# A change to a kernel

A Trainium2 kernel in Tile for eight cores. Each change is traced through the code before it is run; then its result is given, and at the end why.

## The inputs

From the reference program:

~~~python
kernel_name = 'mk_xattn_ffn_d1_seqx_r8_085450'
~~~

The reference program's inputs, by name, type and shape, before any split over the cores:

~~~text
x: bfloat16 [4, 256, 256]
ctx_1024: bfloat16 [4, 256, 128]
L0_xattn_in_proj_w: bfloat16 [256, 128]
L0_xattn_conv_w: bfloat16 [256, 1, 4]
L0_xattn_conv_b: bfloat16 [256]
L0_xattn_x_proj_w: bfloat16 [40, 256]
L0_xattn_dt_proj_w: bfloat16 [256, 8]
L0_xattn_dt_proj_b: bfloat16 [256]
L0_xattn_A_log: bfloat16 [256, 16]
L0_xattn_D: bfloat16 [256]
L0_ffn_router_w: bfloat16 [64, 256]
L0_ffn_w_gate: bfloat16 [64, 128, 256]
L0_ffn_w_up: bfloat16 [64, 128, 256]
L0_ffn_w_down: bfloat16 [64, 256, 128]
~~~

## The kernel

This version passes the check below.

~~~python
import ml_dtypes
import numpy as np
import concourse.bass as bass
from concourse import mybir
from concourse.masks import make_identity
from concourse.libnrt import PhysicalAddress, get_dma_mask_from_physical, logical_to_physical_core_id
ACT = mybir.ActivationFunctionType
OP = mybir.AluOpType
BF = mybir.dt.bfloat16
F32 = mybir.dt.float32
I32 = mybir.dt.int32
ENG = mybir.EngineType
CAP = 32
PIECES = (((0, 128),), ((0, 48), (48, 48), (96, 32)))
def input_shard_spec():
    ab = ("core_a", "core_b")
    return {
        "x": (ab, None, None),
        "ctx_1024": (ab, None, None),
        "L0_xattn_dt_proj_w": ("hbm", None),
        "L0_xattn_dt_proj_b": ("hbm",),
        "L0_xattn_A_log": ("hbm", None),
        "L0_xattn_D": ("hbm",),
    }
def route(arm, rank):
    dst = logical_to_physical_core_id(arm.logical - arm.logical % 8 + rank)
    return PhysicalAddress.from_phys(dst), get_dma_mask_from_physical(int(arm) % 128, dst)
def kernel(tc, ins, outs):
    nc = tc.nc
    V, S, G, T = nc.vector, nc.scalar, nc.gpsimd, nc.tensor
    out = outs[0]
    pid = nc.vector.partition_id()
    half = pid % 2
    other = 1 - half
    bf = lambda a: np.ascontiguousarray(a, dtype=np.float32).astype(ml_dtypes.bfloat16)
    eye = np.eye(128, dtype=np.float32)
    c_exp = nc.inline_tensor(bf(np.repeat(eye, 16, axis=1)), name="c_exp")
    pp = np.arange(128)
    cc_ = np.zeros((128, 137), np.float32)
    cc_[:, 136] = pp % 32 + 1
    cc_[:, 0:128] = pp[:, None] < pp[None, :]
    cc_[:, 128:136] = (pp[:, None] // 16) == np.arange(8)[None, :]
    c_cst = nc.inline_tensor(bf(cc_), name="c_cst")
    c_iot = nc.inline_tensor(bf(np.tile(np.repeat(np.arange(CAP) + 1.0, 8)[None, :], (128, 1))), name="c_iot")
    with tc.manual_schedule(
        engines={ENG.Activation, ENG.DVE, ENG.PE, ENG.Pool}
    ), tc.sbuf_pool(name="cst", bufs=1) as P, tc.sbuf_pool(name="wrk", bufs=2) as W, tc.psum_pool(
        name="ps", bufs=2
    ) as PS:
        def sb(shape, dt, name):
            return P.tile(shape, dt, name=name)
        def bank(tag, dt=F32, bufs=None):
            return PS.tile([128, 512 if dt == F32 else 1024], dt, name=tag, tag=tag, bufs=bufs)
        cst = sb([128, 137], BF, "cst")
        iot_ = sb([128, 256], BF, "iot")
        ctx = sb([128, 2, 128], BF, "ctx")
        inw = sb([128, 2, 128], BF, "inw")
        xp2 = sb([128, 2, 256], BF, "xp2")
        xr = sb([128, 256], BF, "xr")
        cw = sb([128, 2, 4], BF, "cw")
        cbias = sb([128, 2], BF, "cbias")
        xp = sb([40, 256], BF, "xp")
        dtw = sb([128, 8], BF, "dtw")
        dtb = sb([128, 1], BF, "dtb")
        alog = sb([128, 16], BF, "alog")
        dsk = sb([128, 1], BF, "dsk")
        E = sb([128, 2048], BF, "E")
        rw = sb([64, 256], BF, "rw")
        wgn = sb([128, 8, 256], BF, "wgn")
        wun = sb([128, 8, 256], BF, "wun")
        wdn = sb([128, 2, 8, 128], BF, "wdn")
        slot = sb([128, 1], F32, "slot")
        idb = sb([128, 128], BF, "idb")
        idf = sb([128, 128], F32, "idf")
        ldg = nc.gpsimd.dma_start
        ld = nc.sync.dma_start
        ldg = nc.gpsimd.dma_start
        ldg(out=ctx[:], in_=ins["ctx_1024"][0].rearrange("(c p) d -> p c d", p=128))
        make_identity(nc, idb[:])
        idn = idb[:]
        ones = sb([128, 1], BF, "ones")
        G.memset(ones[:], 1.0)
        tri = cst[:, 0:128]
        s8 = cst[:, 128:136]
        iot = iot_[:].rearrange("p (s e) -> p s e", e=8)
        zero = sb([128, 512], BF, "zero")
        V.memset(zero[:], 0.0)
        def warm(n, cols=512):
            dum = PS.tile([128, 512], F32, name="dum", tag="D", bufs=1)
            for _ in range(n):
                T.matmul(dum[:, 0:cols], zero[:, 0:128], zero[:, 0:cols], start=True, stop=True)
        scr = sb([128, 16], BF, "scr")
        V.memset(scr[:, bass.ds(half, 1)], 0.0)
        V.memset(scr[:, bass.ds(other, 1)], 0.0)
        warm(4)
        hT = sb([128, 259], BF, "hT")
        G.memset(hT[:, 0:3], 0.0)
        ldg(out=cbias[:], in_=ins["L0_xattn_conv_b"].rearrange("(c p) -> p c", p=128), allow_slow_non_contiguous=True)
        ldg(out=dtb[:], in_=ins["L0_xattn_dt_proj_b"].rearrange("(p o) -> p o", o=1))
        ldg(out=dsk[:], in_=ins["L0_xattn_D"].rearrange("(p o) -> p o", o=1))
        ld(out=cw[:], in_=ins["L0_xattn_conv_w"].rearrange("(c p) o k -> p c (o k)", p=128))
        ld(out=inw[:], in_=ins["L0_xattn_in_proj_w"].rearrange("(c p) d -> p c d", p=128))
        ld(out=alog[:], in_=ins["L0_xattn_A_log"][:, :])
        ld(out=dtw[:], in_=ins["L0_xattn_dt_proj_w"][:, :])
        ld(out=xp[:], in_=ins["L0_xattn_x_proj_w"][:, :])
        ld(out=rw[:], in_=ins["L0_ffn_router_w"][:, :])
        ld(out=xp2[:], in_=ins["x"][0].rearrange("(s p) d -> p s d", s=2))
        ld(out=E[:], in_=c_exp[:])
        ld(out=cst[:], in_=c_cst[:])
        ld(out=iot_[:], in_=c_iot[:])
        own = bass.ds(nc.sync.partition_id() * 8, 8)
        ld(out=wgn[:], in_=ins["L0_ffn_w_gate"][own].rearrange("e i h -> i e h"))
        ld(out=wun[:], in_=ins["L0_ffn_w_up"][own].rearrange("e i h -> i e h"))
        for c in range(2):
            ld(out=wdn[:, c], in_=ins["L0_ffn_w_down"][own, c * 128 : c * 128 + 128, :].rearrange("e p i -> p e i"))
        yg = [sb([128, 128], BF, f"yg{c}") for c in range(2)]
        yr = sb([128, 128], BF, "yr")
        xnb = sb([128, 256], BF, "xnb")
        xna = sb([128, 8, 256], BF, "xna")
        pk = sb([128, 192], BF, "pk")
        pkr = sb([128, 192], BF, "pkr")
        G.memset(pk[:, 128:192], 0.0)
        by_kind = lambda t: t[:, 0:128].rearrange("p (s k e) -> p k s e", k=2, e=8)
        pcs = [by_kind(pk)[:, c] for c in range(2)]
        pcr = sb([128, 8, 8], BF, "pcr")
        pkT = sb([128, 128], BF, "pkT")
        ptr = nc.dram_tensor("ptr", [16, 8, 128], BF)
        rept = sb([128, 2, 2, 8, 128], BF, "rept")
        part, rp = ([[sb([128, 8, w], BF, f"{nm}{th}{o}") for o, w in PIECES[th]] for th in range(2)] for nm in ("part", "rp"))
        fin = [[sb([128, w], BF, f"fin{th}{o}") for o, w in PIECES[th]] for th in range(2)]
        fina = [sb([128, 8, 128], BF, f"fina{th}") for th in range(2)]
        eps = sb([128, 1], F32, "eps")
        G.memset(eps[:], 1e-5)
        make_identity(nc, idf[:])
        NDA = 5
        dA = [sb([128, 2, 256], F32, f"dA{k}") for k in range(NDA)]
        for k in range(NDA):
            G.memset(dA[k][:, :, 0:1], 0.0)
        for th in range(2):
            G.memset(fina[th][:], 0.0)
        with tc.collective(
            replica_groups=[list(range(8))],
            shared_outs=[yr[:], xna[:], pcr[:], ptr[:], *[t[:] for t in rp[0] + rp[1]], pkr[:], *[t[:] for t in fina]],
            sems=14,
        ) as cc:
            s_y, s_x0, s_x1, s_p, s_c, s_s, *s_rf = cc.sems
            s_r, s_f = ((v[:1], v[1:]) for v in (s_rf[:4], s_rf[4:]))
            def send(dst, src_of, sem, rank_of):
                for arm in tc.SwitchCoreId([ENG.Pool], n=128):
                    r = arm.logical % 8
                    to = rank_of(r)
                    if to is not None:
                        pa, mask = route(arm, to)
                        cc.remote_dma(dst(r), src_of(r), remote_sem=sem, pid=pa.pnc, routing_id=pa.rid, dma_engine_mask=mask)
            dgD = sb([128, 128], BF, "dgD")
            S.preload_act_table_set("natural_log_exp_and_others")
            aneg = sb([128, 16], BF, "aneg")
            aexp = sb([128, 16], F32, "aexp")
            S.activation(aexp[:], alog[:], ACT.Exp)
            S.activation(aneg[:], aexp[:], ACT.Copy, scale=-1.0)
            S.preload_act_table_set("silu_and_others")
            dg = [sb([128, 4, 128], BF, f"dg{c}") for c in range(2)]
            for c in range(2):
                for k in range(4):
                    V.tensor_scalar(out=dg[c][:, k], in0=idn, scalar1=cw[:, c, k : k + 1], scalar2=None, op0=OP.mult)
            wk = sb([128, 2, 4, 128], BF, "wk")
            px = [bank("B"), bank("B")]
            pw = [bank("A"), bank("A")]
            ph = bank("T", BF)
            pt = bank("T", BF)
            dwT = sb([8, 128], BF, "dwT")
            warm(5, 128)
            T.matmul(pw[0][:], inw[:, 0], dg[0][:].rearrange("p k e -> p (k e)"), start=True, stop=True)
            for c in range(2):
                T.transpose(ph[:, c * 128 : c * 128 + 128], ctx[:, c], idn)
            T.matmul(pw[1][:], inw[:, 1], dg[1][:].rearrange("p k e -> p (k e)"), start=True, stop=True)
            T.transpose(pt[0:8, 128:256], dtw[:], idn)
            for k in range(0, 4, 2):
                V.tensor_copy(out=wk[:, 0, k : k + 2].rearrange("p k e -> p (k e)"), in_=pw[0][:, k * 128 : k * 128 + 256])
                if k == 0:
                    V.tensor_copy(out=hT[:, 3:259], in_=ph[:, 0:256])
            S.activation(wk[:, 1].rearrange("p k e -> p (k e)"), pw[1][:], ACT.Copy)
            V.tensor_copy(out=dwT[:], in_=pt[0:8, 128:256])
            EA = sb([128, 2048], BF, "EA")
            def ea(eng, lo, hi):
                eng.tensor_tensor(
                    out=EA[:, lo * 16 : hi * 16].rearrange("p (d n) -> p d n", n=16),
                    in0=E[:, lo * 16 : hi * 16].rearrange("p (d n) -> p d n", n=16),
                    in1=aneg[:].unsqueeze(1).to_broadcast([128, hi - lo, 16]),
                    op=OP.mult,
                )
            ea(G, 32, 128)
            for c in range(2):
                for k in range(4):
                    T.matmul(px[c][:, 0:256], wk[:, c, k], hT[:, k : k + 256], start=k == 0, stop=k == 3)
            pm = bank("A")
            for c in range(2):
                T.matmul(pm[:, c * 128 : c * 128 + 128], xp[0:8, c * 128 : c * 128 + 128], dwT[:], start=True, stop=True)
            for j in range(2):
                T.transpose(pt[:, j * 40 : j * 40 + 40], xp[:, j * 128 : j * 128 + 128], idn[0:40, 0:40])
            rst = sb([64, 6], F32, "rst")
            rmv = sb([64, 2], F32, "rmv")
            V.bn_stats(out=rst[:], in_=rw[:])
            V.bn_aggr(out=rmv[:], in_=rst[:])
            rwc = sb([64, 256], F32, "rwc")
            for c, h in enumerate((half, other)):
                V.tensor_scalar(
                    out=rwc[:, c * 128 : c * 128 + 128], in0=rw[:, bass.ds(h * 128, 128)], scalar1=rmv[:, 0:1], scalar2=None,
                    op0=OP.subtract,
                )
            zst = sb([128, 6], F32, "zst")
            mvz = sb([128, 2], F32, "zmv")
            rsz = sb([128, 1], F32, "rsz")
            V.bn_stats(out=zst[:], in_=xp2[:, bass.ds(half, 1), :].rearrange("p s d -> p (s d)"))
            mT = sb([128, 2, 128], BF, "mT")
            V.tensor_copy(out=mT[:].rearrange("p c d -> p (c d)"), in_=pm[:, 0:256])
            lB = sb([128, 2, 2, 8, 16], BF, "lB")
            for j in range(2):
                V.tensor_copy(
                    out=lB[:, j],
                    in_=pt[:, 0:80].rearrange("p (c m) -> p c m", c=2)[:, :, 8 + 16 * j : 24 + 16 * j].unsqueeze(2).to_broadcast([128, 2, 8, 16]),
                )
            V.tensor_copy(out=xr[:], in_=xp2[:, bass.ds(half, 1), :].rearrange("p s d -> p (s d)"))
            u = sb([128, 2, 256], BF, "u")
            for c in range(2):
                S.activation(u[:, c], px[c][:, 0:256], ACT.Silu, bias=cbias[:, c : c + 1])
            S.preload_act_table_set("natural_log_exp_and_others")
            pd = bank("A")
            for c in range(2):
                T.matmul(pd[:, 0:256], mT[:, c], u[:, c], start=c == 0, stop=c == 1)
            pbc = bank("B")
            for j in range(2):
                for c in range(2):
                    T.matmul(
                        pbc[:, j * 256 : j * 256 + 256], lB[:, j, c].rearrange("p r n -> p (r n)"), u[:, c],
                        start=c == 0, stop=c == 1,
                    )
            warm(2, 256)
            sa = sb([128, 256], F32, "sa")
            dt = sb([128, 256], BF, "dt")
            dtu = sb([128, 256], BF, "dtu")
            BC = sb([128, 2, 256], BF, "BC")
            uo = sb([128, 256], BF, "uo")
            ts = slice(0, 128), slice(128, 256)
            for t in ts:
                V.tensor_scalar(out=sa[:, t], in0=pd[:, t], scalar1=dtb[:], scalar2=30.0, op0=OP.add, op1=OP.min)
            for t in ts:
                S.activation(sa[:, t], sa[:, t], ACT.Exp)
            V.tensor_copy(out=BC[:, 0], in_=pbc[:, 0:256])
            V.tensor_copy(out=uo[:], in_=u[:, bass.ds(half, 1), :].rearrange("p a l -> p (a l)"))
            for t in ts:
                S.activation(sa[:, t], sa[:, t], ACT.Ln, bias=1.0)
            ea(V, 0, 32)
            for t in ts:
                V.scalar_tensor_tensor(out=dt[:, t], in0=pd[:, t], scalar=dtb[:], in1=sa[:, t], op0=OP.add, op1=OP.max)
            for t in ts:
                V.tensor_tensor(out=dtu[:, t], in0=dt[:, t], in1=uo[:, t], op=OP.mult)
            S.activation(BC[:, 1], pbc[:, 256:512], ACT.Copy)
            dskf = sb([128, 1], F32, "dskf")
            S.activation(dskf[:], dsk[:], ACT.Copy)
            S.activation(dgD[:], idn, ACT.Copy, scale=dskf[:])
            V.bn_aggr(out=mvz[:], in_=zst[:])
            szT = sb([128, 256], BF, "szT")
            wgT = sb([128, 2, 8, 128], BF, "wgT")
            wuT = sb([128, 2, 8, 128], BF, "wuT")
            wdT = sb([128, 8, 256], BF, "wdT")
            def tr_gu(src, dst, kc, es, eng=None):
                p = bank("T", BF)
                n = len(es)
                for k, e in enumerate(es):
                    T.transpose(p[:, k * 128 : k * 128 + 128], src[:, e, kc * 128 : kc * 128 + 128], idn)
                to = dst[:, kc, es[0] : es[0] + n].rearrange("p e i -> p (e i)"), p[:, 0 : n * 128]
                if eng is None:
                    return to
                evict(*to, eng)
            def tr_d(q):
                p = bank("T", BF)
                for k in range(4):
                    for hc in range(2):
                        T.transpose(p[:, k * 256 + hc * 128 : k * 256 + hc * 128 + 128], wdn[:, hc, 4 * q + k], idn)
                return wdT[:, 4 * q : 4 * q + 4].rearrange("p e h -> p (e h)"), p[:]
            def evict(dst, src, eng):
                if eng == "S":
                    S.activation(dst, src, ACT.Copy)
                else:
                    V.tensor_copy(out=dst, in_=src)
            NCH = 8
            yps = PS.tile([128, 2, 128], F32, name="yps", tag="Y", bufs=1)
            state = {}
            bb = BC[:, 0:1, :].to_broadcast([128, 2, 256])
            def grow(w, ch, d, p, ks=(0, 1)):
                for k in ks:
                    g = 2 * ch + k
                    T.matmul(p[:, k * 256 : k * 256 + 256], w[:, g * 128 : g * 128 + 128], d[:], start=True, stop=True)
            def decay(ch, pa, ks=slice(0, 2)):
                S.activation(dA[ch % NDA][:, ks, 1:256], pa[:].rearrange("p (k l) -> p k l", k=2)[:, ks, 1:256], ACT.Exp)
            def inject(ch, pu):
                dU = W.tile([128, 2, 256], BF, name="dU", bufs=3)
                S.activation(dU[:].rearrange("p k l -> p (k l)"), pu[:], ACT.Copy)
                G.tensor_tensor(out=state[ch][1][:], in0=dU[:], in1=bb, op=OP.mult)
            def begin(ch):
                state[ch] = [dA[ch % NDA], W.tile([128, 2, 256], BF, name="db", bufs=5)]
            def front(ch, tag="B"):
                begin(ch)
                pa = bank("A")
                pu = bank(tag)
                grow(E, ch, dtu, pu)
                grow(EA, ch, dt, pa)
                inject(ch, pu)
                decay(ch, pa)
            def scan_part(ch, st, ks):
                da, db = state[ch]
                V.tensor_tensor_scan(
                    out=st[:, ks].rearrange("p k l -> p (k l)"), data0=da[:, ks].rearrange("p k l -> p (k l)"),
                    data1=db[:, ks].rearrange("p k l -> p (k l)"), initial=0.0, op0=OP.mult, op1=OP.add,
                )
            def scan(ch):
                st = W.tile([128, 2, 256], BF, name="st", bufs=5)
                scan_part(ch, st, slice(0, 2))
                state[ch] = st
            def start():
                begin(0)
                begin(1)
                pa = bank("A"), bank("A")
                pu = bank("B"), bank("T")
                grow(EA, 0, dt, pa[0])
                grow(E, 0, dtu, pu[0], (0,))
                pu1 = bank("B")
                grow(E, 1, dtu, pu1)
                grow(E, 0, dtu, pu[1], (1,))
                grow(EA, 1, dt, pa[1])
                decay(0, pa[0], slice(0, 1))
                inject(1, pu1)
                decay(0, pa[0], slice(1, 2))
                decay(1, pa[1])
                st = W.tile([128, 2, 256], BF, name="st", bufs=5)
                for k in range(2):
                    V.tensor_tensor(out=state[0][1][:, k], in0=pu[k][:, k * 256 : k * 256 + 256], in1=BC[:, 0], op=OP.mult)
                for k in range(2):
                    scan_part(0, st, slice(k, k + 1))
                state[0] = st
            def back(ch, eng):
                m = W.tile([128, 2, 256], BF, name="m", bufs=4)
                eng.tensor_tensor(out=m[:], in0=state[ch][:], in1=BC[:, 1:2, :].to_broadcast([128, 2, 256]), op=OP.mult)
                state[ch] = m
            def back_mm(ch, last=False):
                m = state[ch]
                for k in range(2):
                    g = 2 * ch + k
                    for h in range(2):
                        T.matmul(
                            yps[:, h, 8 * g : 8 * g + 8], m[:, k, h * 128 : h * 128 + 128], s8,
                            start=False, stop=last and k == 1, skip_group_check=True,
                        )
            gz = sb([128, 256], F32, "gz")
            xc = sb([128, 256], F32, "xc")
            nm = sb([128, 1], F32, "nm")
            sz = sb([128, 256], BF, "sz")
            nmz = sb([128, 1], F32, "nmz")
            nrs = sb([128, 1], F32, "nrs")
            lrs = sb([128, 1], F32, "lrs")
            lo, hi = [0, 1, 2, 3], [4, 5, 6, 7]
            start()
            front(2, "T")
            front(3)
            warm(1)
            scan(1)
            front(4)
            warm(1)
            for h in range(2):
                T.matmul(yps[:, h], uo[:, h * 128 : h * 128 + 128], dgD[:], start=h == 0, stop=False, skip_group_check=True)
            scan(2)
            back(0, V)
            front(5)
            warm(1)
            scan(3)
            back(1, V)
            front(6)
            back_mm(0)
            warm(1)
            S.activation(lrs[:], mvz[:, 1:2], ACT.Ln, bias=eps[:])
            S.activation(rsz[:], lrs[:], ACT.Exp, scale=-0.5)
            S.activation(nmz[:], rsz[:], ACT.Copy, scale=mvz[:, 0:1])
            S.activation(lrs[:], lrs[:], ACT.Copy, scale=-0.5)
            S.activation(nrs[:], rsz[:], ACT.Copy, scale=-1.0)
            scan(4)
            back(2, V)
            back(3, G)
            front(7)
            back_mm(1)
            S.activation(nm[:], mvz[:, 0:1], ACT.Copy, scale=-1.0)
            S.activation(gz[:], xr[:], ACT.Exp, bias=nmz[:], scale=nrs[:])
            S.activation(xc[:], xr[:], ACT.Identity, bias=nm[:])
            S.activation(gz[:], gz[:], ACT.Ln, bias=1.0)
            S.activation(gz[:], gz[:], ACT.Exp, bias=lrs[:], scale=-1.0)
            tr_gu(wgn, wgT, 0, lo, "S")
            warm(1)
            scan(5)
            back_mm(2)
            warm(1)
            tr_gu(wgn, wgT, 0, hi, "S")
            warm(1)
            scan(6)
            back(4, V)
            back(5, G)
            back_mm(3)
            warm(4)
            tr_gu(wgn, wgT, 1, lo, "S")
            back_mm(4)
            warm(1)
            G.tensor_tensor(out=sz[:], in0=xc[:], in1=gz[:], op=OP.mult)
            G.tensor_copy(out=slot[:], in_=cst[:, 136:137])
            scan(7)
            back(6, V)
            prw = bank("A")
            for c in range(2):
                T.transpose(prw[:, c * 64 : c * 64 + 64], rwc[:, c * 128 : c * 128 + 128], idf[0:64, 0:64])
            rwT = sb([128, 2, 64], F32, "rwT")
            S.activation(rwT[:].rearrange("p c e -> p (c e)"), prw[:, 0:128], ACT.Copy)
            back_mm(5)
            psz = bank("A", BF)
            for h in range(2):
                T.transpose(psz[:, h * 128 : h * 128 + 128], sz[:, h * 128 : h * 128 + 128], idn)
            S.activation(szT[:], psz[:, 0:256], ACT.Copy)
            back_mm(6)
            back(7, V)
            back_mm(7, True)
            tr_gu(wgn, wgT, 1, hi, "S")
            tr_gu(wun, wuT, 0, list(range(8)), "S")
            warm(1)
            for c, h in ((1, other), (0, half)):
                V.tensor_tensor(
                    out=yg[c][:], in0=yps[:, bass.ds(h, 1), :].rearrange("p a d -> p (a d)"), in1=szT[:, bass.ds(h * 128, 128)], op=OP.mult
                )
            send(lambda r: yr[:], lambda r: yg[1][:], s_y, lambda r: r ^ 1)
            cc.wait_inc(s_y, 16, acquire=[yr[:]])
            xh = sb([128, 2, 128], F32, "xh")
            pxn = [bank("B"), bank("B")]
            st2 = sb([128, 2, 6], F32, "st2")
            x1T = sb([128, 2, 128], F32, "x1T")
            plg = PS.tile([128, 512], F32, name="plg", tag="Y", bufs=1)
            def resid(c):
                y = yr if c else yg[0]
                V.tensor_tensor(out=xh[:, c], in0=xr[:, bass.ds((other if c else half) * 128, 128)], in1=y[:], op=OP.add)
                T.transpose(pxn[c][:, 0:128], xh[:, c], idf[:])
            resid(0)
            pwu = bank("T", BF)
            def tr_wu1(es):
                for e in es:
                    T.transpose(pwu[:, e * 128 : e * 128 + 128], wun[:, e, 128:256], idn)
            tr_wu1(lo)
            V.bn_stats(out=st2[:, 0], in_=xh[:, 0])
            resid(1)
            tr_wu1(hi)
            V.tensor_copy(out=x1T[:, 0], in_=pxn[0][:, 0:128])
            T.matmul(plg[:, 0:64], x1T[:, 0], rwT[:, 0], start=True, stop=False)
            V.bn_stats(out=st2[:, 1], in_=xh[:, 1])
            mv2 = sb([128, 2], F32, "mv2")
            rs2 = sb([128, 1], F32, "rs2")
            V.bn_aggr(out=mv2[:], in_=st2[:].rearrange("p c s -> p (c s)"))
            S.activation(x1T[:, 1], pxn[1][:, 0:128], ACT.Copy)
            S.activation(rs2[:], mv2[:, 1:2], ACT.Ln, bias=eps[:])
            S.activation(rs2[:], rs2[:], ACT.Exp, scale=-0.5)
            T.matmul(plg[:, 0:64], x1T[:, 1], rwT[:, 1], start=False, stop=True)
            lg = plg[:, 0:64]
            wd0 = tr_d(0)
            S.activation(wuT[:, 1].rearrange("p e i -> p (e i)"), pwu[:], ACT.Copy)
            m8 = sb([128, 8], F32, "m8")
            rep = sb([128, 64], F32, "rep")
            sel = sb([128, 64], BF, "sel")
            nmx = sb([128, 1], F32, "nmx")
            def normal(c):
                V.tensor_scalar(
                    out=xnb[:, c * 128 : c * 128 + 128], in0=xh[:, c], scalar1=mv2[:, 0:1], scalar2=rs2[:], op0=OP.subtract, op1=OP.mult
                )
            def spread(c):
                cc.remote_dma_broadcast_einops(
                    xna[:, :, c * 128 : c * 128 + 128], xnb[:, c * 128 : c * 128 + 128], remote_sem=(s_x0, s_x1)[c], repeat="R t h -> S t R h"
                )
            V.max(out=m8[:], in_=lg)
            normal(0)
            spread(0)
            V.match_replace(out=rep[:], in_to_replace=m8[:], in_values=lg, imm_value=-3.0e38)
            V.tensor_tensor(out=sel[:], in0=rep[:], in1=lg, op=OP.not_equal)
            ppos = bank("A")
            T.matmul(ppos[:, 0:64], tri, sel[:], start=True, stop=True)
            V.scalar_tensor_tensor(out=nmx[:], in0=m8[:, 0:1], scalar=-1.0, in1=rs2[:], op0=OP.mult, op1=OP.mult)
            normal(1)
            V.scalar_tensor_tensor(
                out=pcs[0], in0=ppos[:, 0:64].rearrange("p (s e) -> p s e", e=8), scalar=1.0,
                in1=sel[:].rearrange("p (s e) -> p s e", e=8), op0=OP.add, op1=OP.mult,
            )
            cc.remote_dma_broadcast_einops(pcr[:], pcs[0], remote_sem=s_p, rearrange="R t S e -> S t R e")
            spread(1)
            pcn = bank("A")
            T.matmul(pcn[0:1, 0:64], ones[:], sel[:], start=True, stop=True)
            ex = sb([128, 64], F32, "ex")
            sm = sb([128, 1], F32, "sm")
            S.activation(ex[:], lg, ACT.Exp, bias=nmx[:], scale=rs2[:], accum_out=sm[:])
            S.preload_act_table_set("silu_and_others")
            evict(*wd0, "V")
            V.reciprocal(out=sm[:], in_=sm[:])
            V.scalar_tensor_tensor(
                out=pcs[1], in0=ex[:].rearrange("p (s e) -> p s e", e=8), scalar=sm[:],
                in1=sel[:].rearrange("p (s e) -> p s e", e=8), op0=OP.mult, op1=OP.mult,
            )
            wd1 = tr_d(1)
            warm(1)
            ppk = bank("A", BF)
            T.transpose(ppk[:, 0:128], pk[:, 0:128], idn)
            S.activation(pkT[:], ppk[:, 0:128], ACT.Copy)
            S.activation(pk[0:1, 128:192], pcn[0:1, 0:64], ACT.Copy)
            cc.remote_dma_broadcast_einops(ptr[:], pkT[:], remote_sem=s_c, rearrange="R (S m) t -> S m R t")
            warm(1)
            cc.wait_inc(s_p, 16, acquire=[pcr[:]])
            cc.wait_inc(s_x0, 16, acquire=[xna[:, :, 0:128]])
            cc.wait_inc(s_x1, 16, acquire=[xna[:, :, 128:256]])
            oh = sb([128, 8, CAP, 8], BF, "oh")
            xg = sb([128, 2, 2, 8, 4, CAP], BF, "xg")
            hm = sb([128, 2, 8, 4, CAP], BF, "hm")
            pwT = sb([128, 2, 8, 128], BF, "pwT")
            def onehot(r0, r1):
                rs = slice(r0, r1, 2)
                n = len(range(r0, r1, 2))
                V.tensor_tensor(
                    out=oh[:, rs], in0=iot.unsqueeze(1).to_broadcast([128, n, CAP, 8]),
                    in1=pcr[:, rs].unsqueeze(2).to_broadcast([128, n, CAP, 8]), op=OP.is_equal,
                )
            pgs = {}
            def gather_mm(k, kcs=(0, 1)):
                r = 2 * (k % 4) + k // 4
                if k not in pgs:
                    pgs[k] = bank("BABATYDB"[k], bufs=1 if k in (5, 6) else None)
                for c in kcs:
                    kc = c ^ r % 2
                    T.matmul(
                        pgs[k][:, kc * 256 : kc * 256 + 256], xna[:, r, c * 128 : c * 128 + 128], oh[:, r].rearrange("p s e -> p (s e)"),
                        start=True, stop=True,
                    )
            def gather_out(k, eng):
                src = pgs[k][:].rearrange("p (k s e) -> p k e s", k=2, e=8)
                dst = xg[:, :, k // 4, :, k % 4, :]
                if eng == "S":
                    S.activation(dst, src, ACT.Copy)
                else:
                    V.tensor_copy(out=dst, in_=src)
            def experts(rh, qs=(0, 1)):
                for q in qs:
                    pg = bank("A")
                    pu = bank("B")
                    for wt, p in ((wgT, pg), (wuT, pu)):
                        for j in range(4):
                            e = 4 * q + j
                            for kc in range(2):
                                T.matmul(
                                    p[:, j * 128 : j * 128 + 128], wt[:, kc, e], xg[:, kc, rh, e].rearrange("p r s -> p (r s)"),
                                    start=kc == 0, stop=kc == 1,
                                )
                    sg = W.tile([128, 512], BF, name="sg", bufs=2)
                    S.activation(sg[:], pg[:], ACT.Silu)
                    V.tensor_tensor(
                        out=hm[:, rh, 4 * q : 4 * q + 4].rearrange("p e r s -> p (e r s)"), in0=sg[:], in1=pu[:], op=OP.mult
                    )
            def scatter_w(rh, step):
                rs = slice(rh, 8, 2)
                dst = pwT[:, :, 4 * rh : 4 * rh + 4]
                if step == 0:
                    V.tensor_scalar(out=dst, in0=rept[:, 0, :, rs], scalar1=slot[:], scalar2=None, op0=OP.is_equal)
                else:
                    V.tensor_tensor(out=dst, in0=dst, in1=rept[:, 1, :, rs], op=OP.mult)
            def down(r, tag, eng):
                py = bank(tag, bufs=1 if tag in "YD" else None)
                for q in range(2):
                    for j in range(4):
                        e = 4 * q + j
                        T.matmul(
                            py[32 * j : 32 * j + 32, q * 256 : q * 256 + 256], hm[:, r // 4, e, r % 4, :], wdT[:, e],
                            start=True, stop=True, tile_position=(0, 32 * j),
                        )
                ys = W.tile([128, 512], BF, name="ys", bufs=8)
                if len(eng) == 2:
                    for q in range(2):
                        evict(ys[:, q * 256 : q * 256 + 256], py[:, q * 256 : q * 256 + 256], eng[q])
                else:
                    evict(ys[:], py[:], eng)
                return ys
            def combine(th, j, k, n, tag, engs):
                o, w = PIECES[th][j]
                pc = bank(tag, bufs=1 if tag in "YD" else None)
                for b in range(n):
                    for q in range(2):
                        T.matmul(
                            pc[:, b * 2 * w : b * 2 * w + 2 * w], pwT[:, q, 4 * th + k + b],
                            yss[4 * th + k + b][:, q * 256 : q * 256 + 256].rearrange("p (c h) -> p c h", c=2)[:, :, o : o + w],
                            start=q == 0, stop=q == 1,
                        )
                p = part[th][j][:, 2 * k : 2 * k + 2 * n].rearrange("p s h -> p (s h)")
                m = 2 * n * w // len(engs)
                for c, eng in enumerate(engs):
                    evict(p[:, c * m : c * m + m], pc[:, c * m : c * m + m], eng)
            def exchange(th, j):
                cc.remote_dma_broadcast_einops(
                    rp[th][j][:], part[th][j][:], remote_sem=s_r[th][j], rearrange="R t S h -> S t R h"
                )
            pfs = {}
            def total(th, j, tag):
                pf = pfs[th, j] = bank(tag, bufs=1 if tag in "YD" else None)
                o, w = PIECES[th][j]
                for r in range(8):
                    T.matmul(pf[:, 0:w], idn, rp[th][j][:, r], start=r == 0, stop=r == 7)
            def total_out(th, j):
                o, w = PIECES[th][j]
                V.tensor_tensor(
                    out=fin[th][j][:], in0=pfs[th, j][:, 0:w], in1=xres[:, th, o : o + w], op=OP.add
                )
            def spill():
                key = sb([1, 64], F32, "key")
                eid = sb([1, 64], I32, "eid")
                top = sb([1, 64], F32, "top")
                topi = sb([1, 64], I32, "topi")
                ov = sb([1, 64], F32, "ov")
                nov = sb([1, 1], F32, "nov")
                novi = sb([1, 1], I32, "novi")
                G.iota(eid[:], pattern=[[1, 64]], base=0, channel_multiplier=0)
                V.tensor_copy(out=key[:], in_=eid[:])
                V.scalar_tensor_tensor(out=key[:], in0=cnt[:], scalar=64.0, in1=key[:], op0=OP.mult, op1=OP.add)
                for k in range(8):
                    V.max(out=top[:, 8 * k : 8 * k + 8], in_=key[:])
                    V.match_replace(out=key[:], in_to_replace=top[:, 8 * k : 8 * k + 8], in_values=key[:], imm_value=-1.0)
                V.tensor_copy(out=topi[:], in_=top[:])
                V.tensor_scalar(out=topi[:], in0=topi[:], scalar1=63, scalar2=None, op0=OP.bitwise_and)
                V.tensor_scalar(out=ov[:], in0=cnt[:], scalar1=float(CAP), scalar2=None, op0=OP.is_gt)
                V.tensor_reduce(out=nov[:], in_=ov[:], op=OP.add, axis=mybir.AxisListType.X)
                V.tensor_copy(out=novi[:], in_=nov[:])
                cov = sb([128, 2, 64], F32, "cov")
                xnn = sb([128, 256], BF, "xnn")
                xnT = sb([128, 2, 2, 128], BF, "xnT")
                far = xna[:].rearrange("p (b s) h -> p b s h", s=2)[:, bass.ds(pid // 2, 1), bass.ds(other, 1), :].rearrange("p b s h -> p (b s h)")
                for w, (k, x, order) in enumerate(((pk, xnb[:], (half, other)), (pkr, far, (other, half)))):
                    kind = by_kind(k)
                    V.scalar_tensor_tensor(
                        out=cov[:, w].rearrange("p (s e) -> p s e", e=8), in0=kind[:, 0], scalar=float(CAP), in1=kind[:, 1], op0=OP.is_gt, op1=OP.mult
                    )
                    for c, h in enumerate(order):
                        V.tensor_copy(out=xnn[:, bass.ds(h * 128, 128)], in_=x[:, c * 128 : c * 128 + 128])
                    p = bank("T", BF)
                    for c in range(2):
                        T.transpose(p[:, c * 128 : c * 128 + 128], xnn[:, c * 128 : c * 128 + 128], idn)
                    V.tensor_copy(out=xnT[:, w].rearrange("p c t -> p (c t)"), in_=p[:, 0:256])
                n = nc.values_load(novi[0:1, 0:1], min_val=1, max_val=62, skip_runtime_bounds_check_because="1024 pairs twice, over 32 each")
                ws = sb([128, 3, 256], BF, "ws")
                wsT = sb([128, 3, 2, 128], BF, "wsT")
                hs = sb([128, 128], BF, "hs")
                with tc.For_i(0, n, 1) as i:
                    e = nc.values_load(topi[0:1, bass.ds(i, 1)], min_val=0, max_val=63, skip_runtime_bounds_check_because="six bits")
                    ld(out=ws[:, 0], in_=ins["L0_ffn_w_gate"][bass.ds(e, 1)].rearrange("a i h -> i (a h)"))
                    ld(out=ws[:, 1], in_=ins["L0_ffn_w_up"][bass.ds(e, 1)].rearrange("a i h -> i (a h)"))
                    ld(
                        out=ws[:, 2].rearrange("p (c i) -> p c i", c=2),
                        in_=ins["L0_ffn_w_down"][bass.ds(e, 1)].rearrange("a (c p) i -> p (a c) i", p=128),
                    )
                    p = bank("T", BF)
                    for k in range(3):
                        for c in range(2):
                            T.transpose(p[:, (2 * k + c) * 128 : (2 * k + c) * 128 + 128], ws[:, k, c * 128 : c * 128 + 128], idn)
                    S.activation(wsT[:].rearrange("p k c i -> p (k c i)"), p[:, 0:768], ACT.Copy)
                    for w, h in enumerate((half, other)):
                        pg = bank("A")
                        for k in range(2):
                            for c in range(2):
                                T.matmul(pg[:, k * 128 : k * 128 + 128], wsT[:, k, c], xnT[:, w, c], start=c == 0, stop=c == 1)
                        S.activation(hs[:], pg[:, 0:128], ACT.Silu)
                        V.tensor_tensor(out=hs[:], in0=hs[:], in1=pg[:, 128:256], op=OP.mult)
                        py = bank("B")
                        T.matmul(py[:, 0:256], hs[:], wsT[:, 2].rearrange("p c h -> p (c h)"), start=True, stop=True)
                        xo = xres[:, bass.ds(h, 1), :].rearrange("p s d -> p (s d)")
                        V.scalar_tensor_tensor(
                            out=xo, in0=py[:, bass.ds(half * 128, 128)], scalar=cov[:, w, bass.ds(e, 1)], in1=xo, op0=OP.mult, op1=OP.add
                        )
            def give(th, j):
                o, w = PIECES[th][j]
                cc.remote_dma_broadcast_einops(
                    fina[th][:, :, o : o + w], fin[th][j][:], remote_sem=s_f[th][j], repeat="R p f -> S p R f"
                )
            onehot(0, 4)
            onehot(4, 8)
            send(lambda r: pkr[:], lambda r: pk[:], s_s, lambda r: r ^ 1)
            for c in range(2):
                for k in range(2):
                    gather_mm(k, (c,))
            gather_mm(2)
            gather_mm(3)
            onehot(1, 8)
            for k in range(4):
                gather_out(k, "SV"[k % 2])
            cc.wait_inc(s_c, 16, acquire=[ptr[:]])
            rows_e = ptr[:].rearrange("(k q j) r t -> k j q (r t)", k=2, q=2)
            for k in range(2):
                for j in range(4):
                    ld(
                        out=rept[32 * j : 32 * j + 32, k].rearrange("p q r t -> p q (r t)"),
                        in_=rows_e[k, j].unsqueeze(0).to_broadcast([32, 2, 1024]),
                    )
            cc.wait_inc(s_s, 16, acquire=[pkr[:]])
            for k in range(4, 8):
                gather_mm(k)
                gather_out(k, "SV"[k % 2])
            evict(*wd1, "V")
            experts(0)
            scatter_w(0, 0)
            experts(1, (0,))
            scatter_w(0, 1)
            yss = [down(0, "Y", "S"), down(1, "D", "S"), down(2, "A", "S"), down(3, "B", "V")]
            scatter_w(1, 0)
            experts(1, (1,))
            scatter_w(1, 1)
            xres = sb([128, 2, 128], F32, "xres")
            for c, h in enumerate((half, other)):
                V.tensor_tensor(
                    out=xres[:, bass.ds(h, 1), :].rearrange("p s d -> p (s d)"),
                    in0=xp2[:, bass.ds(h, 1), bass.ds(half * 128, 128)].rearrange("p s d -> p (s d)"), in1=yg[c][:], op=OP.add,
                )
            cnt = sb([1, 64], F32, "cnt")
            V.tensor_tensor(out=cnt[:], in0=pk[0:1, 128:192], in1=pkr[0:1, 128:192], op=OP.max)
            mx = sb([1, 8], F32, "mx")
            V.max(out=mx[:], in_=cnt[:])
            most = sb([1, 1], I32, "most")
            V.tensor_copy(out=most[:], in_=mx[:, 0:1])
            combine(0, 0, 0, 2, "T", "S")
            combine(0, 0, 2, 2, "Y", "S")
            exchange(0, 0)
            yss += [down(4, "D", "V"), down(5, "A", "S"), down(6, "B", "V"), down(7, "Y", "S")]
            nmost = nc.values_load(most[0:1, 0:1], min_val=0, max_val=128, skip_runtime_bounds_check_because="a count of 128 tokens")
            combine(1, 0, 0, 2, "T", "V")
            combine(1, 1, 0, 2, "D", "S")
            combine(1, 2, 0, 2, "A", "S")
            combine(1, 0, 2, 2, "B", "V")
            cc.wait_inc(s_r[0][0], 16, acquire=[rp[0][0][:]])
            exchange(1, 0)
            combine(1, 1, 2, 2, "T", "S")
            exchange(1, 1)
            combine(1, 2, 2, 2, "A", "V")
            exchange(1, 2)
            total(0, 0, "Y")
            with tc.If(nmost > CAP):
                spill()
            total_out(0, 0)
            give(0, 0)
            for j in range(3):
                cc.wait_inc(s_r[1][j], 16, acquire=[rp[1][j][:]])
            for j in range(3):
                total(1, j, "BAB"[j])
                total_out(1, j)
                give(1, j)
            rows = out[:, :, :].rearrange("b (s p) f -> p s b f", s=2)
            for th in range(2):
                for sem in s_f[th]:
                    cc.wait_inc(sem, 16, acquire=[fina[th][:]])
                nc.sync.dma_start(out=rows[:, th], in_=fina[th][:].rearrange("p (b c) f -> p b (c f)", c=2))
~~~

## The check

Each version is built for the chip and then run in the instruction-level simulator with its race detector on. The run must end, and the outputs must be finite and agree with the reference within bounds. A version can fail by a data race, a semaphore race, a deadlock, NaN or inf, wrong values, a read of memory that it has not written, or a refusal by the build. The simulator fills memory that was never written with NaN and refuses most reads of bytes that still belong to an earlier tile. Tile gives a tile its slot at its first write; tiles of one tag take their slots in the order in which the code first writes them, while other ready work may be reordered; a deadlock over slots is found when the kernel is built.

## Change 1, to the kernel above

~~~diff
--- before.py
+++ after.py
@@ -506,7 +506,7 @@
             )
             wd1 = tr_d(1)
             warm(1)
-            ppk = bank("A", BF)
+            ppk = bank("Y", BF, bufs=1)
             T.transpose(ppk[:, 0:128], pk[:, 0:128], idn)
             S.activation(pkT[:], ppk[:, 0:128], ACT.Copy)
             S.activation(pk[0:1, 128:192], pcn[0:1, 0:64], ACT.Copy)
@@ -621,6 +621,8 @@
                 ov = sb([1, 64], F32, "ov")
                 nov = sb([1, 1], F32, "nov")
                 novi = sb([1, 1], I32, "novi")
+                cnt = sb([1, 64], F32, "cnt")
+                V.tensor_tensor(out=cnt[:], in0=pk[0:1, 128:192], in1=pkr[0:1, 128:192], op=OP.max)
                 G.iota(eid[:], pattern=[[1, 64]], base=0, channel_multiplier=0)
                 V.tensor_copy(out=key[:], in_=eid[:])
                 V.scalar_tensor_tensor(out=key[:], in0=cnt[:], scalar=64.0, in1=key[:], op0=OP.mult, op1=OP.add)
@@ -694,6 +696,22 @@
             for k in range(4):
                 gather_out(k, "SV"[k % 2])
             cc.wait_inc(s_c, 16, acquire=[ptr[:]])
+            xres = sb([128, 2, 128], F32, "xres")
+            pidg = G.partition_id()
+            halfg = pidg % 2
+            otherg = 1 - halfg
+            for c, h in enumerate((halfg, otherg)):
+                G.tensor_tensor(
+                    out=xres[:, bass.ds(h, 1), :].rearrange("p s d -> p (s d)"),
+                    in0=xp2[:, bass.ds(h, 1), bass.ds(halfg * 128, 128)].rearrange("p s d -> p (s d)"), in1=yg[c][:], op=OP.add,
+                )
+            over = sb([1, 2, 64], F32, "over")
+            for c, k in enumerate((pk, pkr)):
+                G.tensor_scalar(out=over[:, c], in0=k[0:1, 128:192], scalar1=float(CAP), scalar2=None, op0=OP.is_gt)
+            sum_over = sb([1, 1], F32, "sum_over")
+            G.tensor_reduce(out=sum_over[:], in_=over[:].rearrange("p c e -> p (c e)"), op=OP.add, axis=mybir.AxisListType.XYZWC)
+            over_i = sb([1, 1], I32, "over_i")
+            G.tensor_copy(out=over_i[:], in_=sum_over[:])
             rows_e = ptr[:].rearrange("(k q j) r t -> k j q (r t)", k=2, q=2)
             for k in range(2):
                 for j in range(4):
@@ -714,23 +732,11 @@
             scatter_w(1, 0)
             experts(1, (1,))
             scatter_w(1, 1)
-            xres = sb([128, 2, 128], F32, "xres")
-            for c, h in enumerate((half, other)):
-                V.tensor_tensor(
-                    out=xres[:, bass.ds(h, 1), :].rearrange("p s d -> p (s d)"),
-                    in0=xp2[:, bass.ds(h, 1), bass.ds(half * 128, 128)].rearrange("p s d -> p (s d)"), in1=yg[c][:], op=OP.add,
-                )
-            cnt = sb([1, 64], F32, "cnt")
-            V.tensor_tensor(out=cnt[:], in0=pk[0:1, 128:192], in1=pkr[0:1, 128:192], op=OP.max)
-            mx = sb([1, 8], F32, "mx")
-            V.max(out=mx[:], in_=cnt[:])
-            most = sb([1, 1], I32, "most")
-            V.tensor_copy(out=most[:], in_=mx[:, 0:1])
             combine(0, 0, 0, 2, "T", "S")
             combine(0, 0, 2, 2, "Y", "S")
             exchange(0, 0)
             yss += [down(4, "D", "V"), down(5, "A", "S"), down(6, "B", "V"), down(7, "Y", "S")]
-            nmost = nc.values_load(most[0:1, 0:1], min_val=0, max_val=128, skip_runtime_bounds_check_because="a count of 128 tokens")
+            nover = nc.values_load(over_i[0:1, 0:1], min_val=0, max_val=128, skip_runtime_bounds_check_because="128 comparisons")
             combine(1, 0, 0, 2, "T", "V")
             combine(1, 1, 0, 2, "D", "S")
             combine(1, 2, 0, 2, "A", "S")
@@ -742,7 +748,7 @@
             combine(1, 2, 2, 2, "A", "V")
             exchange(1, 2)
             total(0, 0, "Y")
-            with tc.If(nmost > CAP):
+            with tc.If(nover > 0):
                 spill()
             total_out(0, 0)
             give(0, 0)
~~~

### Trace

1. The diff, hunk by hunk.
 - Hunk 1: `ppk` moves from tag "A" (2 slots) to tag "Y" with `bufs=1`. It is a PSUM bank viewed as BF.
 - Hunk 2: `spill()` gains `cnt` [1,64] F32 and the `V.tensor_tensor` max of `pk[0:1, 128:192]` and `pkr[0:1, 128:192]`.
 - Hunk 3: after `cc.wait_inc(s_c, ...)` come `xres`, computed on Pool with registers `pidg`, `halfg` and `otherg`. Then come `over` [1,2,64], `sum_over` and `over_i`, all on Pool, reading `pk` and `pkr`.
 - Hunk 4: the VectorE `xres`, `cnt`, `mx` and `most` are removed, and `nover` is loaded from `over_i`.
 - Hunk 5: the condition becomes `nover > 0`.

2. Hunk 1, slots. Can tag "Y" deadlock? Its first writes run `yps`, `plg`, `ppk`, `pgs[5]`, `down(0)`, `combine(0,0,2)`, `down(7)`, `total(0,0)`.
 - The readers of `plg` are `V.max`, `match_replace`, the `sel` compare and the `ex` activation.
 - `T.transpose(ppk...)` reads `pk[:, 0:128]`. Its second half is `pcs[1]`, made from `ex` and `sel`, so every reader of `plg` already precedes the transpose by data.
 - `ppk` is released by the `pkT` copy on ScalarE. That copy needs only the transpose, so `pgs[5]` gets the bank.
 No cycle arises.

3. Hunk 1, the other side. Tag "A" now runs `ppos`, `pcn`, `pgs[1]`, `pgs[3]`. `pgs[1]` takes the slot of `ppos`, last read by `pcs[0]`. `pgs[3]` takes the slot of `pcn`, read by `S.activation(pk[0:1, 128:192], pcn...)`. Both readers come earlier in the code and depend on neither gather. The bank total stays A2 + B2 + T2 + D1 + Y1 = 8. Viewing one bank as 1024 BF elements gives 2048 bytes, one bank. The transpose writes 128 unit-step 2-byte elements, an even count, so every pair fills an aligned word.

4. Hunk 2. Is `cnt` written before its use in `spill()`? The new max stands above `in0=cnt[:]` and above the `is_gt` that makes `ov`. Both its inputs start at partition 0, so the quadrants agree. The `If` comes after `cc.wait_inc(s_s, 16, acquire=[pkr[:]])` in the code, so this read of `pkr` is covered. `cnt` has no remaining user outside `spill()`.

5. Hunk 3, `xres` on Pool. Its operands `xp2`, `yg[c]` and `xres` are all SBUF, so the rule that GpSimd has no PSUM access is kept. The registers come from `G.partition_id()`, the engine that uses them. For rank 3, `halfg` = 1 and `otherg` = 0. Then c=0 writes `xres[:, 1]` from `xp2[:, 1, 128:256]` plus `yg[0]`, and c=1 writes `xres[:, 0]` from `xp2[:, 0, 128:256]` plus `yg[1]`. These are the same indices as in the removed lines. `yg` was written by VectorE long before, and the consumers `total_out` and `spill` come later. This part closes.

6. Hunk 3, the counts. The loop is `for c, k in enumerate((pk, pkr))`.
 - For c=0, `pk[0:1, 128:192]` is written locally by the `S.activation` from `pcn`, and local tracking orders that read.
 - For c=1, the read is `pkr[0:1, 128:192]`. Who writes those bytes? No local instruction does. `pkr[:]` is in `shared_outs`, and the only writer is the partner core, through `send(lambda r: pkr[:], lambda r: pk[:], s_s, lambda r: r ^ 1)`, whose arrival raises `s_s`.

7. Which wait covers that read? The lines in order are:
 - `send(... s_s ...)`
 - the gathers and `onehot(1, 8)`
 - `gather_out` for k = 0 to 3
 - `cc.wait_inc(s_c, 16, acquire=[ptr[:]])`
 - the new Pool block
 - the eight `rept` loads
 - `cc.wait_inc(s_s, 16, acquire=[pkr[:]])`
 The only acquire of `pkr` stands below the new read. In the version before, the first reader of `pkr` was the `cnt` max, well below that wait. The new block carries the read above it.

8. Could an earlier wait order it indirectly? The candidates are `s_y`, `s_p`, `s_x0`, `s_x1` and `s_c`.
 - `s_c` counts the `ptr` broadcast, which the partner issues in the code before its `s_s` send. Reaching 16 on `s_c` therefore says nothing about a later DMA.
 - The other four belong to earlier transfers still.
 - Even a later transfer's completion would not serve: the Trainium skill's DMA page says that DMAs on the same engine or queue are not ordered, and that only the full completion increment shows the data has landed.
 Local Pool order does not help either, because the local `send` writes the partner's `pkr`, not this core's. Nothing orders the partner's write with this read.

9. What does the read meet in time? On this core, Pool issues its `send`, then two adds of 128 elements, the `pk` compare, and the `pkr` compare. The partner's transfer of 128 x 192 bf16 carries a fixed cost near 2 µs by the same skill page. The two accesses can fall either way, varying with the skew between cores. If the read comes first, the bytes were never written and hold NaN; if not, the value may be right. In both cases the remote write and the local read remain unordered, on every one of the eight cores.

10. Remaining places.
 - `sum_over` reduces one partition over 128 values on Pool; `over_i` is an int32 copy between 0 and 128, matching `max_val=128`.
 - `nover > 0` holds exactly when some count of `pk` or `pkr` exceeds 32, equivalent to the removed `nmost > CAP`.
 - `nover` is loaded after the `s_s` wait, but its value was computed from the earlier read, so the later wait does not repair it.
 - The added tiles take a few hundred bytes per partition, so no space sum is needed.

11. Weighing. Hunks 1, 2, 4 and 5 close. Hunk 3 reads `pkr` before `cc.wait_inc(s_s, 16, acquire=[pkr[:]])`, the sole line ordering the partner's write. The unordered pair exists on every schedule, so a data race on SBUF is the leading forecast. A report of never-written bytes is the nearest alternative, since it depends on the read winning the race.

Verdict before the run: it fails with a data race (chance of passing: 6 in 100).

### Result

The version read memory that it had not written, or went out of bounds.

~~~text
concourse.bass_interp.WorkerFailure: Worker process crashed during simulation: 1 (exit code 1), 4 (exit code 1), 5 (exit code 1), 6 (exit code 1), 7 (exit code 1), 8 (exit code 1)
Worker 1 raised RuntimeError: Attempt to read data for sbuf tensor pkr_172 (id: 37) accessed memory that's uninitialized
(The other workers' errors are in this exception's `raised`, and on stderr.)
~~~

## Trying a fix

Steps 6 and 7 found it: worker 1's uninitialized `pkr_172` is the `pkr` that `over` compares above `cc.wait_inc(s_s, 16, acquire=[pkr[:]])`. That declaration binds only later accesses, so it must stand before the comparison; the Pool block can then stay where the change put it.

~~~diff
--- before.py
+++ after.py
@@ -706,4 +706,5 @@
                     in0=xp2[:, bass.ds(h, 1), bass.ds(halfg * 128, 128)].rearrange("p s d -> p (s d)"), in1=yg[c][:], op=OP.add,
                 )
+            cc.wait_inc(s_s, 16, acquire=[pkr[:]])
             over = sb([1, 2, 64], F32, "over")
             for c, k in enumerate((pk, pkr)):
@@ -720,5 +721,4 @@
                         in_=rows_e[k, j].unsqueeze(0).to_broadcast([32, 2, 1024]),
                     )
-            cc.wait_inc(s_s, 16, acquire=[pkr[:]])
             for k in range(4, 8):
                 gather_mm(k)
~~~

The comparison of `pkr` now follows the acquire, and so do the reads in `spill()`. Every core issues its `s_s` send before this block, so Pool's wait closes no cycle. One increment of 16 is still announced once, and no tile is added. What stays open is the Pool `tensor_reduce` over `XYZWC` and the int32 load, neither of which the first run is shown to have reached. Chance of passing: 85 in 100.

The patched version passed the check.

The run confirms that the moved declaration is enough in the simulator; the patched version was not run on a chip. The patch cures the fault and keeps the whole change: the Pool block stays early and the condition stays `nover > 0`. Pool's comparison of `pkr` now waits for the partner's transfer, and the load of `nover` waits in turn for the result. Both hunks are one move, and no other place needs mending.

## Why change 1 failed

The rule is a settled fact about the tool: `cc.wait_inc` by default executes nothing, and later accesses of the acquired buffer, not earlier ones, wait for the count. Before the change, the first reader of `pkr`, the `cnt` maximum, stood below the declaration.

A chip would be harmed: the DMA page of the Trainium skill gives the full semaphore count as the sign that data has landed. An early read takes stale counts, so `nover` may be wrong and `spill()` skipped or entered wrongly.

The trace in hindsight. Steps 6 and 7 found the cause; step 11 chose the wrong form of failure. Step 9 left the timing open, "can fall either way", and step 11 ranked "a data race on SBUF" first because "the unordered pair exists on every schedule". It assumed that the detector would report the pair before the early read was refused. The printed check lists a read of memory that the version has not written as a failure of its own. `pkr` is written only by a transfer that step 9 itself puts near 2 µs, and the Pool work counted there between `send` and the read is short. An early read was therefore likely on at least some cores, and one stops the run.

Step 8 is loose in weighing `s_c` by what its arrival would show: `wait_inc(s_c, ...)` acquires `ptr` alone, so it holds no read of `pkr` whatever the order of sends. Step 10's "after the `s_s` wait" treats a declaration as an executed wait; its conclusion stands. Step 2 is wrong that the second half of `pk[:, 0:128]` is `pcs[1]`: `by_kind` splits the columns as `(s k e)`, so the two kinds alternate in groups of eight. The transpose reads all 128 columns, so that conclusion stands too.

To carry over. When a read of a buffer filled by another core is moved up, check that the `cc.wait_inc` acquiring that buffer is still written above it. If it is not, and no other wait orders the read with the transfer, the two are unordered. Where nothing has written the buffer before and the read is likely to come before the transfer lands, a refused uninitialized read is the likelier report; otherwise a race report can come.
